# A change to a kernel

A Trainium2 kernel in raw Bass. Each change is traced through the code before it is run; then its result is given, and at the end why.

## The inputs

From the reference program:

~~~python
kernel_name = 'mk_perceiver_d2_seqx_r4_e2bc2f'
~~~

The reference program's inputs, by name, type and shape:

~~~text
x: float32 [1, 256, 512]
ctx_512: float32 [1, 4096, 128]
L0_xattn_Wq: float32 [512, 512]
L0_xattn_Wkv_expand: float32 [1024, 128]
L0_xattn_Wout: float32 [512, 512]
L0_attn_Wq: float32 [512, 1024]
L0_attn_Wk: float32 [512, 2048]
L0_attn_Wv: float32 [512, 2048]
L0_attn_Wb: float32 [512, 16]
L0_attn_Wa: float32 [512, 8]
L0_attn_A_log: float32 [8]
L0_attn_dt_bias: float32 [8]
L0_attn_conv_q_w: float32 [1024, 1, 4]
L0_attn_conv_k_w: float32 [2048, 1, 4]
L0_attn_conv_v_w: float32 [2048, 1, 4]
L0_attn_Wg: float32 [512, 1024]
L0_attn_norm_w: float32 [128]
L0_attn_Wo: float32 [1024, 512]
L0_ffn_gate_w: float32 [64, 512]
L0_ffn_w13: float32 [64, 512, 512]
L0_ffn_w2: float32 [64, 512, 256]
L1_xattn_Wq: float32 [2048, 512]
L1_xattn_w_kc_q: float32 [16, 128, 384]
L1_xattn_w_kc_kv: float32 [16, 128, 128]
L1_xattn_W_qr: float32 [16, 384, 64]
L1_xattn_W_kr: float32 [16, 128, 64]
L1_xattn_Wo: float32 [512, 2048]
L1_attn_mask: int32 [2, 1, 512]
L1_attn_in_proj_w: float32 [8512, 512]
L1_attn_conv_w: float32 [4352, 1, 4]
L1_attn_conv_b: float32 [4352]
L1_attn_A_log: float32 [64]
L1_attn_dt_bias: float32 [64]
L1_attn_D: float32 [64]
L1_attn_norm_w: float32 [4096]
L1_attn_out_proj_w: float32 [512, 4096]
L1_ffn_gate_w: float32 [8, 512]
L1_ffn_w1: float32 [8, 512, 1024]
L1_ffn_w2: float32 [8, 1024, 512]
L1_ffn_w3: float32 [8, 512, 1024]
~~~

## The kernel

This version passes the check below. Parts that the changes do not touch are left out, as marked.

~~~python
from contextlib import ExitStack
import numpy as np
import concourse.bass as bass
from concourse import mybir
F32 = mybir.dt.float32
F32R = mybir.dt.float32r
ACT = mybir.ActivationFunctionType
ALU = mybir.AluOpType
AX_X = mybir.AxisListType.X
P = 128
TOK = 256
TT = TOK // P
D = 512
KT = D // P
# ... lines 15 to 47 left out
class Chain:
    def __init__(self, eng, sem):
        self.eng, self.sem, self.n = eng, sem, 0
# ... lines 51 to 54 left out
    def wait(self):
        self.eng.wait_ge(self.sem, self.n)
    def wait_before_last(self):
        self.eng.wait_ge(self.sem, self.n - 1)
# ... lines 59 to 62 left out
def open_env(nc, ctx, io):
    e = Env()
    e.nc, e.io = nc, io
    def sb(name, shape):
        return ctx.enter_context(nc.sbuf_tensor("sb_" + name, shape, F32))
    e.ps = ctx.enter_context(nc.psum_tensor("banks", [P, 8, 512], F32))
    e.fixed = sb("fixed", [P, C_N])
    e.small = sb("small", [P, S_N])
    e.xres = sb("xres", [P, TT, D])
    e.xnbuf = sb("xnbuf", [P, 2 * TT * D])
    e.xn = e.xnbuf[:, 0:TT * D].rearrange("p (t d) -> p t d", t=TT)
    e.xnT = e.xnbuf[:, TT * D:2 * TT * D].rearrange("p (k t) -> p k t", k=KT)
# ... lines 75 to 83 left out
    e.w_used = ctx.enter_context(nc.semaphore("w_used"))
    e.boot = ctx.enter_context(nc.semaphore("boot"))
    e.n0 = 0
# ... lines 87 to 89 left out
def layer_sems(nc, ctx, tag, names):
    return {n: ctx.enter_context(nc.semaphore(f"{tag}_{n}")) for n in names}
# ... lines 92 to 106 left out
def stream(sp, e, first, count):
    lo = first + RING if first or e.preloaded else 0
    hi = min(first + count + RING, e.slots)
# ... lines 110 to 116 left out
    if turns > 1:
        with sp.Fori(0, turns) as i:
            for u in range(RING):
                sp.wait_ge(e.w_used, i * RING + (lo + u - RING + 1))
# ... lines 121 to 126 left out
def load_slot(sp, e, n, u):
    sp.wait_ge(e.w_used, n - RING + 1)
    sp.dma_start(e.ring[:, u, :], e.io["wall"][n]).then_inc(e.w_in[u], 16)
def slot_in(eng, e, n):
    eng.wait_ge(e.w_in[n % RING], 16 * (n // RING + 1))
    return e.ring[:, n % RING, :]
def ln_vector(dve, e, s):
# ... lines 134 to 142 left out
    for t in range(TT):
        dve.tensor_scalar(e.xn[:, t, :], e.xres[:, t, :], e.mv[:, t, 0:1], e.std[:, t:t + 1],
                          ALU.subtract, ALU.mult).then_inc(s["ln_xn"], 1)
    dve.wait_ge(s["ln_turned"], 1)
    dve.tensor_copy(e.xnT[:, 0:2, :], e.ps[:, 0, :].rearrange("p (k t) -> p k t", k=2)).then_inc(s["ln_done"], 1)
def ln_scalar(act, e, s):
# ... lines 149 to 151 left out
    act.activation(e.xnT[:, 2:4, :], e.ps[:, 1, :].rearrange("p (k t) -> p k t", k=2), ACT.Copy)\
# ... lines 153 to 165 left out
def open_split(sb, scope):
    return [sb(n, [P, 4, KT, P], F32R, scope) for n in ("w_hi", "w_lo")] + \
        [sb(n, [P, KT, TOK], F32R, scope) for n in ("x_hi", "x_lo")]
def tile_of(w, i):
    return w.rearrange("p (k n) -> p k n", k=KT)[:, :, (i % 6) * P:(i % 6 + 1) * P]
def split_x_hi(act, e, s, x_hi):
    act.wait_ge(s["ln_done"], 2)
    act.activation(x_hi[:, :, :], e.xnT[:, :, :], ACT.Copy).then_inc(s["x_hi"], 1)
def split_x_lo(dve, e, s, x_hi, x_lo):
    dve.wait_ge(s["x_hi"], 1)
    dve.tensor_tensor(x_lo[:, :, :], e.xnT[:, :, :], x_hi[:, :, :].bitcast(F32), ALU.subtract).then_inc(s["x_lo"], 1)
def split_w_hi(act, e, s, i, w_hi):
    w = slot_in(act, e, e.n0 + i // 6)
    if i >= 4:
        act.wait_ge(s["tile_mm"], i - 3)
    act.activation(w_hi[:, i % 4, :, :], tile_of(w, i), ACT.Copy).then_inc(s["w_hi"], 1)
def split_w_lo(pool, e, s, i, w_hi, w_lo):
    w = slot_in(pool, e, e.n0 + i // 6)
    pool.wait_ge(s["w_hi"], i + 1)
    pool.tensor_tensor(w_lo[:, i % 4, :, :], tile_of(w, i), w_hi[:, i % 4, :, :].bitcast(F32), ALU.subtract)\
        .then_inc(s["w_lo"], 1)
def project_tile(pe, e, s, i, split):
    w_hi, w_lo, x_hi, x_lo = split
# ... lines 189 to 193 left out
    for k in range(KT):
        out = e.ps[:, i % 4, 0:TOK]
        last = pe.matmul(out, w_hi[:, i % 4, k, :], x_hi[:, k, :], start=(k == 0), stop=False)
        if k == 0 and i and i % 6 == 0:
            last.then_inc(e.w_used, 1)
        pe.matmul(out, w_hi[:, i % 4, k, :], x_lo[:, k, :], start=False, stop=False)
        last = pe.matmul(out, w_lo[:, i % 4, k, :], x_hi[:, k, :], start=False, stop=(k == KT - 1))
# ... lines 201 to 203 left out
def tap_scalar(act, s, i, conv, bank, tap):
    if i >= CR:
        act.wait_ge(s["silu"], i - CR + 1)
    act.activation(conv, bank, ACT.Copy, scale=tap).then_inc(s["tap"], 1)
# ... lines 208 to 228 left out
def layer_l0x(e, first_layer=True):
    nc, ps, fixed = e.nc, e.ps, e.fixed
    NH, HD = 16, 32
    G = 4
    SCALE = float(np.float32(1.0) / np.sqrt(np.float32(HD)))
    n0 = e.n0
    with ExitStack() as ctx:
        def sb(name, shape):
            return ctx.enter_context(nc.sbuf_tensor("l0x_" + name, shape, F32))
        s = layer_sems(nc, ctx, "l0x", LN_SEMS + [
            "k_mm", "v_mm", "q_mm", "kqv", "score_mm", "masked", "top", "prob", "turn_mm", "turned", "o_mm",
            "o_sb", "oT_mm", "oT_sb", "out_mm", "dve_self"])
        ctxT = sb("ctxT", [P, TOK])
        kT = sb("kT", [P, 4, TOK])
        v = sb("v", [P, TT, D])
# ... lines 244 to 248 left out
        o = sb("o", [P, TT, D])
        oT = sb("oT", [P, KT, TOK])
        causal = fixed[:, C_CAUSAL:C_CAUSAL + 2 * P]
        with nc.Block(no_gpsimd_drain=True) as block:
            @block.sync
            def _(sp):
# ... lines 255 to 258 left out
                stream(sp, e, n0, N_L0X)
            @block.tensor
            def _(pe):
                pe.wait_ge(e.boot, 64)
                w = slot_in(pe, e, n0)
# ... lines 264 to 272 left out
                for m in range(4):
                    for k in range(KT):
                        last = pe.matmul(ps[:, 6 + m // 2, (m % 2) * TOK:(m % 2 + 1) * TOK],
                                         w[:, k * D + m * P:k * D + (m + 1) * P], e.xnT[:, k, :],
# ... lines 277 to 279 left out
                pe.nop().then_inc(e.w_used, 1)
                for g in range(4):
                    r = slice(32 * g, 32 * g + 32)
# ... lines 283 to 297 left out
                    last.then_inc(s["turn_mm"], 1)
                    pe.wait_ge(s["turned"], 2 * (g + 1))
                    for m in range(G):
                        h = 4 * m + g
                        hs = slice(HD * h, HD * (h + 1))
# ... lines 303 to 313 left out
                w = slot_in(pe, e, n0 + 1)
                for t in range(TT):
                    for k in range(KT):
                        last = pe.matmul(ps[:, 2 + t, :], oT[:, k, t * P:(t + 1) * P], w[:, k * D:(k + 1) * D],
                                         start=(k == 0), stop=(k == KT - 1))
                    last.then_inc(s["out_mm"], 1)
                pe.wait_ge(s["out_mm"], TT)
                pe.nop().then_inc(e.w_used, 1)
            @block.scalar
            def _(act):
# ... lines 324 to 326 left out
                act.activation(v[:, :, :], ps[:, 4:6, :], ACT.Copy).then_inc(s["kqv"], 1)
                act.wait_ge(s["q_mm"], 1)
                act.activation(qT[:, :, :].rearrange("p a b -> p (a b)"),
                               ps[:, 6:8, :].rearrange("p a b -> p (a b)"), ACT.Copy).then_inc(s["kqv"], 1)
                for g in range(4):
# ... lines 332 to 339 left out
                    act.wait_ge(s["turn_mm"], g + 1)
                    act.activation(pT[:, :, :, :].rearrange("p a b c -> p (a b c)")[:, 1024:1536],
                                   ps[:, 5, :], ACT.Copy)\
                        .then_inc(s["turned"], 1)
            @block.vector
            def _(dve):
# ... lines 346 to 351 left out
                for g in range(4):
                    dve.wait_ge(s["score_mm"], g + 1)
                    if g:
                        dve.wait_ge(s["turn_mm"], g)
# ... lines 356 to 368 left out
                    dve.wait_ge(s["turn_mm"], g + 1)
# ... lines 370 to 383 left out
                for t in range(TT):
                    dve.wait_ge(s["out_mm"], t + 1)
                    me.did(dve.tensor_tensor(e.xres[:, t, :], e.xres[:, t, :], ps[:, 2 + t, :], ALU.add))
        clear_sems(nc, s)
    e.n0 += N_L0X
def layer_moe(e, tag, n_experts, parts, top_k, router_at):
    nc, ps = e.nc, e.ps
    n0 = e.n0
# ... lines 392 to 394 left out
    INNER = 256
    W2 = KT * 2 * INNER
    NV = max(n_experts, 8) + (8 - top_k)
    with ExitStack() as ctx:
        def sb(name, shape, dt=F32):
            return ctx.enter_context(nc.sbuf_tensor(f"{tag}_{name}", shape, dt))
# ... lines 401 to 413 left out
        w2_hi, w2_lo = sb("w2_hi", [P, 2, 2 * D], F32R), sb("w2_lo", [P, 2, 2 * D], F32R)
# ... lines 415 to 426 left out
        def first_hi(act, at):
            b, slot = at[1] % 2, (n0 + at[1]) % RING
            act.wait_ge(e.w_in[slot], at[0] * 16 + 16 * ((n0 + at[1]) // RING + 1))
            if not early(at, 2):
                act.wait_ge(s["first_mm"], count(at, 2, -2))
            act.activation(w1_hi[:, b, :], e.ring[:, slot, 0:W2], ACT.Copy).then_inc(s["w1_hi"], 1)
        def first_lo(dve, at):
            b, slot = at[1] % 2, (n0 + at[1]) % RING
            dve.wait_ge(s["w1_hi"], count(at, 1, 1))
            dve.tensor_tensor(w1_lo[:, b, :], e.ring[:, slot, 0:W2], w1_hi[:, b, :].bitcast(F32), ALU.subtract)\
                .then_inc(s["w1_lo"], 1)
        def second_hi(act, at):
            b, slot = at[1] % 2, (n0 + at[1]) % RING
            if not early(at, 2):
                act.wait_ge(s["second_mm"], count(at, 2, -2))
            act.activation(w2_hi[:, b, :], e.ring[:, slot, W2:SLOT], ACT.Copy).then_inc(s["w2_hi"], 1)
        def second_lo(dve, at):
            b, slot = at[1] % 2, (n0 + at[1]) % RING
            dve.wait_ge(s["w2_hi"], count(at, 1, 1))
            dve.tensor_tensor(w2_lo[:, b, :], e.ring[:, slot, W2:SLOT], w2_hi[:, b, :].bitcast(F32), ALU.subtract)\
                .then_inc(e.w_used, 1)
        def first_half(pe, at):
# ... lines 449 to 452 left out
            for f in range(4):
                out = ps[:, 2 * b + f // 2, (f % 2) * TOK:(f % 2 + 1) * TOK]
                for k in range(KT):
                    w = slice(k * 2 * INNER + f * P, k * 2 * INNER + (f + 1) * P)
# ... lines 457 to 461 left out
        def second_half(pe, at):
            b = at[1] % 2
            pe.wait_ge(s["h_lo"], count(at, 1, 1))
            pe.wait_ge(e.w_used, count(at, 1, n0 + 1))
            if not early(at, 2):
                pe.wait_ge(s["added"], count(at, 2, -2))
            for t in range(TT):
                out, tok = ps[:, 4 + 2 * b + t, :], slice(t * P, (t + 1) * P)
                for k in range(2):
                    w = slice(k * D, (k + 1) * D)
# ... lines 472 to 488 left out
        def inner_hi(act, at):
# ... lines 490 to 493 left out
            act.activation(h_hi[:, b, :, :].rearrange("p k t -> p (k t)"), h[:, b, :], ACT.Copy)\
                .then_inc(s["h_hi"], 1)
        def inner_lo(dve, at):
            b = at[1] % 2
            dve.wait_ge(s["h_hi"], count(at, 1, 1))
            dve.tensor_tensor(h_lo[:, b, :, :].rearrange("p k t -> p (k t)"), h[:, b, :],
                              h_hi[:, b, :, :].rearrange("p k t -> p (k t)").bitcast(F32), ALU.subtract)\
# ... lines 501 to 536 left out
        def all_steps(eng, step):
            for u in range(RING):
                step(eng, (0, u))
            with eng.Fori(1, TURNS - 1) as i:
                for u in range(RING):
                    step(eng, (i, u))
            for u in range(RING):
                step(eng, (TURNS - 1, u))
        with nc.Block(no_gpsimd_drain=True) as block:
            @block.sync
            def _(sp):
                if tag == "l0f":
                    rope_sync(sp, e)
                stream(sp, e, n0, steps)
# ... lines 551 to 568 left out
            def _(act):
# ... lines 570 to 573 left out
                act.activation(x_hi[:, :, :], e.xnT, ACT.Copy).then_inc(s["x_hi"], 1)
# ... lines 575 to 585 left out
            def _(dve):
# ... lines 587 to 591 left out
                dve.tensor_tensor(x_lo[:, :, :], e.xnT, x_hi[:, :, :].bitcast(F32), ALU.subtract)\
# ... lines 593 to 623 left out
                me.did(dve.tensor_tensor(comb[:, :, :], prob[:, :, 0:n_experts], left[:, :, 0:n_experts],
                                         ALU.subtract))
# ... lines 626 to 632 left out
    e.n0 += steps
# ... lines 634 to 666 left out
def layer_l0a(e):
    nc, ps = e.nc, e.ps
    n0 = e.n0
# ... lines 670 to 676 left out
    with ExitStack() as ctx:
        def sb(name, shape, dt=F32, scope=ctx):
            return scope.enter_context(nc.sbuf_tensor("l0a_" + name, shape, dt))
        s = layer_sems(nc, ctx, "l0a", LN_SEMS + SPLIT_SEMS + [
# ... lines 681 to 686 left out
            "sq", "ss_mm", "rms", "rinv", "rb_mm", "gated", "y", "out_mm"])
        big = {i: sb(f"big{i}", [P, 4096]) for i in (0, 1, 3, 4, 5)}
        mid = {i: sb(f"mid{i}", [P, 2048]) for i in (0, 3)}
        with ExitStack() as scope:
            split = open_split(sb, scope)
# ... lines 692 to 723 left out
        S = big[1][:, 2048:4096].rearrange("p (b h d) -> p b h d", b=2, h=NH)
        sq = big[3][:, 0:2048].rearrange("p (h t) -> p h t", h=NH)
        yT = big[3][:, 2048:4096].rearrange("p (h t) -> p h t", h=NH)
# ... lines 727 to 743 left out
        with nc.Block(no_gpsimd_drain=True) as block:
            @block.sync
            def _(sp):
                stream(sp, e, n0, N_L0A)
            @block.tensor
            def _(pe):
# ... lines 750 to 773 left out
                for i in range(TILES):
# ... lines 775 to 778 left out
                    project_tile(pe, e, s, i, split)
                pe.wait_ge(s["silu"], TILES)
                pe.nop().then_inc(e.w_used, 1)
# ... lines 782 to 831 left out
                for h in range(NH):
                    if h >= 2:
                        pe.wait_ge(s["g_sb"], h - 1)
                    for c in range(NC):
                        at = slice(c * P, (c + 1) * P)
# ... lines 837 to 870 left out
                def level_xy(n):
# ... lines 872 to 879 left out
                    for c in range(NC):
                        at = slice(c * P, (c + 1) * P)
# ... lines 882 to 893 left out
                for c in range(NC):
                    at = slice(c * P, (c + 1) * P)
# ... lines 896 to 936 left out
                for t in range(TT):
                    for h in range(NH):
                        w = slot_in(pe, e, n0 + 8 + h // 4)
                        last = pe.matmul(ps[:, 6 + t, :], yT[:, h, t * P:(t + 1) * P],
                                         w[:, (h % 4) * D:(h % 4 + 1) * D], start=(h == 0), stop=(h == NH - 1))
                    last.then_inc(s["out_mm"], 1)
                pe.wait_ge(s["out_mm"], TT)
                for _ in range(2):
                    pe.nop().then_inc(e.w_used, 1)
            @block.scalar
            def _(act):
                me = Chain(act, s["act_self"])
                ln_scalar(act, e, s)
                split_x_hi(act, e, s, split[2])
                for i in range(AHEAD):
                    split_w_hi(act, e, s, i, split[0])
# ... lines 953 to 961 left out
                me.did(act.activation(r_negA, r_negA, ACT.Copy, scale=-1.0))
# ... lines 963 to 965 left out
                for i in range(CONV_TILES):
                    if i + AHEAD < TILES:
                        split_w_hi(act, e, s, i + AHEAD, split[0])
# ... lines 969 to 973 left out
                    act.activation(pad[:, i % CR, 3:3 + TOK], ps[:, i % 4, 0:TOK], ACT.Copy).then_inc(s["tile_ev"], 1)
# ... lines 975 to 982 left out
                for i in range(CONV_TILES, TILES):
                    if i + AHEAD < TILES:
                        split_w_hi(act, e, s, i + AHEAD, split[0])
# ... lines 986 to 988 left out
                    if i == CONV_TILES:
                        act.wait_ge(s["cols_mm"], 1)
                        act.activation(cols[:, 0:112], ps[:, 5, 0:112], ACT.Copy).then_inc(s["cols"], 1)
# ... lines 992 to 994 left out
                def squared(n, bank):
# ... lines 996 to 999 left out
                for h in range(NH):
                    act.wait_ge(s["kt_mm"], h + 1)
                    squared(n, ps[:, h % 2, :])
                    n += 1
                    act.activation(ktm[:, h, :, :].rearrange("p c d -> p (c d)"), ps[:, h % 2, :], ACT.Copy)\
                        .then_inc(s["kt_sb"], 1)
                    if h % 2 == 0:
                        act.wait_ge(s["qt_mm"], h // 2 + 1)
                        squared(n, ps[:, 2 + h // 2 % 2, :])
                        n += 1
                        act.activation(qtm[:, h:h + 2, :, :].rearrange("p h t d -> p (h t d)"),
                                       ps[:, 2 + h // 2 % 2, :], ACT.Copy).then_inc(s["qt_sb"], 1)
# ... lines 1012 to 1014 left out
                for m in range(2 * NC):
                    c, x = divmod(m, 2)
                    act.wait_ge(s["kn_mm"], m + 1)
                    act.activation(keyT[:, 4 * x:4 * x + 4, c * P:(c + 1) * P],
                                   ps[:, x, :].rearrange("p (h r) -> p h r", h=4), ACT.Copy).then_inc(s["kn_sb"], 1)
                for j in range(4):
                    act.wait_ge(s["qn_mm"], j + 1)
                    act.activation(QT[:, 2 * j:2 * j + 2, :].rearrange("p h t -> p (h t)"), ps[:, 2 + j % 2, :],
                                   ACT.Copy).then_inc(s["qn_sb"], 1)
                act.wait_ge(s["scan"], NH)
                for c in range(NC):
                    act.wait_ge(s["kb_mm"], 2 * c + 2)
                    act.activation(KbT[:, 4:8, c * P:(c + 1) * P], ps[:, 5, :].rearrange("p (h r) -> p h r", h=4),
                                   ACT.Copy).then_inc(s["kb_a"], 1)
                for j in range(4):
                    act.wait_ge(s["qc_mm"], j + 1)
                    act.activation(QcT[:, 2 * j:2 * j + 2, :].rearrange("p h t -> p (h t)"), ps[:, j % 2, :],
                                   ACT.Copy).then_inc(s["qc_sb"], 1)
                for n in range(NH, NH * LEVELS):
# ... lines 1034 to 1036 left out
                    act.activation(Y[:, n % 2, :, :].rearrange("p c d -> p (c d)"), ps[:, n % 2, :], ACT.Copy)\
                        .then_inc(s["y_sb"], 1)
                for c in range(NC):
                    for x in range(2):
# ... lines 1041 to 1043 left out
                        act.activation(U[:, 4 * x:4 * x + 4, :].rearrange("p h d -> p (h d)"), ps[:, 2 + x, :],
                                       ACT.Copy).then_inc(s["u_sb"], 1)
                    act.wait_ge(s["o_mm"], c + 1)
                    act.activation(OT[:, :, c * CTOK:(c + 1) * CTOK],
                                   ps[:, 6 + c % 2, :].rearrange("p (h t) -> p h t", h=NH), ACT.Copy)\
# ... lines 1049 to 1056 left out
            def _(pool):
                for i in range(TILES):
                    split_w_lo(pool, e, s, i, *split[0:2])
# ... lines 1060 to 1074 left out
                for c in range(1, NC - 1):
                    for x in range(2):
# ... lines 1077 to 1079 left out
                        hh = slice(4 * x, 4 * x + 4)
# ... lines 1081 to 1083 left out
            def _(dve):
                me = Chain(dve, s["dve_self"])
                ln_vector(dve, e, s)
                split_x_lo(dve, e, s, split[2], split[3])
# ... lines 1088 to 1101 left out
                def rows_end():
# ... lines 1103 to 1106 left out
                    for c in range(NC):
                        at = slice(c * P, (c + 1) * P)
# ... lines 1109 to 1192 left out
                for n in range(NH * LEVELS):
                    l, h = divmod(n, NH)
                    x, xt = (v[:, h, :, :].rearrange("p c d -> p (c d)") for v in (X, XT))
                    if l == 0:
                        dve.wait_ge(s["y_mm"], n + 1)
                        dve.tensor_tensor(x, ident4, ps[:, n % 2, :], ALU.subtract).then_inc(s["x_up"], 1)
                        dve.wait_ge(s["g_mm"], NH)
                        dve.tensor_tensor(xt, ident4, CTm[:, n % 2, :, :].rearrange("p c d -> p (c d)"),
                                          ALU.subtract).then_inc(s["xt_up"], 1)
# ... lines 1202 to 1206 left out
                    if l < LEVELS - 1:
                        dve.wait_ge(s["x_up"], n - NH + 1)
                        dve.tensor_tensor(x, x, ps[:, 2 + n % 2, :], ALU.subtract).then_inc(s["x_up"], 1)
                    dve.tensor_tensor(xt, xt, ps[:, 4 + n % 2, :], ALU.subtract).then_inc(s["xt_up"], 1)
                dve.wait_ge(s["ct"], NH * LEVELS)
                for c in range(NC):
                    for x in range(2):
                        hh = slice(4 * x, 4 * x + 4)
# ... lines 1215 to 1225 left out
                    for x in range(2):
                        hh = slice(4 * x, 4 * x + 4)
# ... lines 1228 to 1237 left out
                dve.scalar_tensor_tensor(out=yT[:, :, :], in0=OT[:, :, :], scalar=small[:, S_ANORM:S_ANORM + 1],
# ... lines 1239 to 1243 left out
                flat = yT[:, :, :].rearrange("p h t -> p (h t)")
                dve.tensor_tensor(flat, flat, ps[:, 2:6, :].rearrange("p a n -> p (a n)"), ALU.mult)\
                    .then_inc(s["y"], 1)
                for t in range(TT):
                    dve.wait_ge(s["out_mm"], t + 1)
                    me.did(dve.tensor_tensor(e.xres[:, t, :], e.xres[:, t, :], ps[:, 6 + t, :], ALU.add))
        clear_sems(nc, s)
    e.n0 += N_L0A
# ... lines 1252 to 1258 left out
def open_rope(e, ctx):
    nc = e.nc
    def sb(name, shape):
        return ctx.enter_context(nc.sbuf_tensor("rope_" + name, shape, F32))
# ... lines 1263 to 1290 left out
def layer_l1x(e):
    nc, ps = e.nc, e.ps
    n0 = e.n0
# ... lines 1294 to 1297 left out
    PAIRS = NH // 2
    with ExitStack() as ctx:
        def sb(name, shape, dt=F32, scope=ctx):
            return scope.enter_context(nc.sbuf_tensor("l1x_" + name, shape, dt))
        s = layer_sems(nc, ctx, "l1x", LN_SEMS + [
            "dve_self", "tables", "kvT_mm", "kvT_hi", "kvT_lo", "kv_hi", "kv_lo", "q_mm", "q_sb", "big_mm", "big_d", "rotated", "qr_mm", "qr_sb",
            "q2_mm", "q2_sb", "cur_in", "cur", "score_mm", "tops", "top", "exp", "turn_mm", "p_hi", "p_lo", "ctx_mm",
            "taken", "take", "rescale", "cT_mm", "cT_sb", "lat_mm", "lat_sb", "out_mm"])
        kvT_hi, kvT_lo = sb("kvT_hi", [P, CTX], F32R), sb("kvT_lo", [P, CTX], F32R)
        kv = sb("kv", [P, CT, 2, P], F32R)
        with ExitStack() as scope:
            rope_q = sb("rope_q", [P, 2, 3, TOK], scope=scope)
            q1 = sb("q1", [P, 2, TOK], scope=scope)
            rc = sb("rc", [P, 3, TOK], scope=scope)
            qr = sb("qr", [64, 2, TOK], scope=scope)
# ... lines 1313 to 1330 left out
        def all_steps(eng, step):
# ... lines 1332 to 1334 left out
            with eng.Fori(1, PAIRS) as i:
# ... lines 1336 to 1338 left out
            last = PAIRS - 1
# ... lines 1340 to 1343 left out
        with nc.Block(no_gpsimd_drain=True) as block:
            @block.sync
            def _(sp):
                sp.dma_start(rope_q[:, :, :, :].rearrange("p a b c -> p (a b c)"), e.io["rope_q"])\
                    .then_inc(s["tables"], 16)
                stream(sp, e, n0, N_L1X)
            @block.tensor
            def _(pe):
# ... lines 1352 to 1361 left out
                def q_of(h):
                    w = head(slot_in(pe, e, n0 + h // 2), h)
                    if h >= 2:
                        pe.wait_ge(s["q_sb"], h - 1)
                    for k in range(KT):
                        last = pe.matmul(ps[:, h % 2, 0:TOK], w[:, L1X_WQ + k * P:L1X_WQ + (k + 1) * P],
                                         e.xnT[:, k, :], start=(k == 0), stop=(k == KT - 1))
                        if k == 0 and used[0]:
                            last.then_inc(e.w_used, 1)
                            used[0] = False
                    last.then_inc(s["q_mm"], 1)
                def big_of(h):
                    w = head(e.ring[:, (n0 + h // 2) % RING, :], h)
# ... lines 1375 to 1382 left out
                def qr_of(h):
                    w = head(e.ring[:, (n0 + h // 2) % RING, :], h)
# ... lines 1385 to 1391 left out
                def q2_of(h):
                    w = head(e.ring[:, (n0 + h // 2) % RING, :], h)
# ... lines 1394 to 1400 left out
                for h in range(NH + 3):
# ... lines 1402 to 1407 left out
                    if h >= 3:
                        if used[0]:
                            pe.wait_ge(s["q2_mm"], h - 3)
                            pe.nop().then_inc(e.w_used, 1)
# ... lines 1412 to 1414 left out
                pe.nop().then_inc(e.w_used, 1)
                pe.wait_ge(s["q2_sb"], NH)
                def score(at, b):
# ... lines 1418 to 1424 left out
                    out, q = ps[:, b, :], slice(qt * P, (qt + 1) * P)
                    k = slice(half * 2048 + b * 512, half * 2048 + (b + 1) * 512)
# ... lines 1427 to 1430 left out
                def turn_group(at, q):
# ... lines 1432 to 1440 left out
                    last.then_inc(s["turn_mm"], 1)
# ... lines 1442 to 1487 left out
                def latent(j):
                    w = slot_in(pe, e, n0 + PAIRS + j // 2)
# ... lines 1490 to 1492 left out
                    for x in range(2):
                        h = 2 * j + x
                        at = 4 * D + (h % 4) * P
# ... lines 1496 to 1498 left out
                def project(j):
                    pe.wait_ge(s["lat_sb"], j + 1)
                    w = slot_in(pe, e, n0 + PAIRS + j // 2)
                    for x in range(2):
                        h = 2 * j + x
                        for t in range(TT):
                            last = pe.matmul(ps[:, 6 + t, :], cx[:, h, t * P:(t + 1) * P],
                                             w[:, (h % 4) * D:(h % 4 + 1) * D], start=(h == 0), stop=(h == NH - 1))
                            if j % 2 == 0 and x == 0 and t == 0 and j:
                                last.then_inc(e.w_used, 1)
                    if j == PAIRS - 1:
                        last.then_inc(s["out_mm"], 1)
                pe.wait_ge(s["take"], TAKE * 4 * PAIRS)
                for j in range(PAIRS + 2):
                    if j < PAIRS:
                        turn_pair(j)
                    if 1 <= j <= PAIRS:
# ... lines 1516 to 1518 left out
                pe.wait_ge(s["out_mm"], 1)
                pe.nop().then_inc(e.w_used, 1)
            @block.scalar
            def _(act):
                for g in range(CT // 4):
                    act.wait_ge(s["kvT_mm"], g + 1)
                    act.activation(kvT_hi[:, g * 512:(g + 1) * 512], ps[:, 2 + g % 6, :], ACT.Copy)\
                        .then_inc(s["kvT_hi"], 1)
                ln_scalar(act, e, s)
                for h in range(NH + 3):
                    if h == 4:
                        act.activation(kv[:, :, 0, :], e.kvr[:, :, :], ACT.Copy).then_inc(s["kv_hi"], 1)
                    if h < NH:
# ... lines 1532 to 1534 left out
                        act.activation(q1[:, h % 2, :], ps[:, h % 2, 0:TOK], ACT.Copy).then_inc(s["q_sb"], 1)
                    if 2 <= h <= NH + 1:
# ... lines 1537 to 1540 left out
                        act.activation(qr[:, x % 2, :], ps[0:64, 4 + x % 2, 0:TOK], ACT.Copy)\
                            .then_inc(s["qr_sb"], 1)
                    if h >= 3:
                        x = h - 3
                        act.wait_ge(s["q2_mm"], x + 1)
                        act.activation(q2T[:, x, :], ps[:, 6 + x % 2, 0:TOK], ACT.Copy).then_inc(s["q2_sb"], 1)
                def hi(at, q):
                    turn, u = at
                    n = (turn * SUBS + u) * 4 + q
                    act.wait_ge(s["turn_mm"], n + 1)
                    if not (isinstance(turn, int) and n < 4):
                        act.wait_ge(s["ctx_mm"], n - 3)
                    act.activation(pT_hi[:, q, :, :].rearrange("p a b -> p (a b)"), ps[:, 4 + q % 2, :], ACT.Copy)\
# ... lines 1554 to 1579 left out
                for j in range(PAIRS):
                    act.wait_ge(s["lat_mm"], j + 1)
                    act.activation(cx[:, 2 * j:2 * j + 2, :].rearrange("p a b -> p (a b)"), ps[:, 2 + j % 2, :],
                                   ACT.Copy).then_inc(s["lat_sb"], 1)
            @block.gpsimd
            def _(pool):
# ... lines 1586 to 1588 left out
                def rest(x):
                    pool.tensor_tensor(cur_lo[:, x, :], cur[:, x, :], cur_hi[:, x, :].bitcast(F32), ALU.subtract)\
# ... lines 1591 to 1596 left out
                with pool.Fori(1, PAIRS) as i:
# ... lines 1598 to 1604 left out
            def _(dve):
                me = Chain(dve, s["dve_self"])
                for g in range(CT // 4):
                    dve.wait_ge(s["kvT_hi"], g + 1)
                    dve.tensor_tensor(kvT_lo[:, g * 512:(g + 1) * 512], ps[:, 2 + g % 6, :],
                                      kvT_hi[:, g * 512:(g + 1) * 512].bitcast(F32), ALU.subtract)\
# ... lines 1611 to 1613 left out
                for h in range(NH):
                    if h == 4:
                        dve.wait_ge(s["kv_hi"], 1)
                        dve.tensor_tensor(kv[:, :, 1, :], e.kvr[:, :, :], kv[:, :, 0, :].bitcast(F32), ALU.subtract)\
# ... lines 1618 to 1656 left out
                def lo(at, q):
                    n = (at[0] * SUBS + at[1]) * 4 + q
                    dve.wait_ge(s["p_hi"], n + 1)
                    dve.tensor_tensor(pT_lo[:, q, :, :].rearrange("p a b -> p (a b)"), ps[:, 4 + q % 2, :],
                                      pT_hi[:, q, :, :].rearrange("p a b -> p (a b)").bitcast(F32), ALU.subtract)\
# ... lines 1662 to 1724 left out
                dve.wait_ge(s["take"], TAKE * 4 * PAIRS)
                for j in range(PAIRS):
                    dve.wait_ge(s["cT_mm"], j + 1)
                    if j >= 2:
                        dve.wait_ge(s["lat_mm"], j - 1)
                    dve.tensor_copy(ccT[:, j % 2, 0:2, :].rearrange("p a b -> p (a b)"), ps[:, j % 2, :])\
                        .then_inc(s["cT_sb"], 1)
                dve.wait_ge(s["out_mm"], 1)
                for t in range(TT):
                    dve.tensor_tensor(e.xres[:, t, :], e.xres[:, t, :], ps[:, 6 + t, :], ALU.add)\
                        .then_inc(s["cT_sb"], 1)
        clear_sems(nc, s)
    e.n0 += N_L1X
def layer_l1a(e):
    nc, ps = e.nc, e.ps
    n0 = e.n0
    NH, HD = 64, 64
    INNER = NH * HD
    F = INNER // P
    CONV_TILES = 2 + F
    ROWS_MIDDLE, ROWS_END = (8, 14, 20), 28
    GROUPS = 8
    GH = NH // GROUPS
    PAIRS = NH // 2
    with ExitStack() as ctx:
        def sb(name, shape, dt=F32, scope=ctx):
            return scope.enter_context(nc.sbuf_tensor("l1a_" + name, shape, dt))
        s = layer_sems(nc, ctx, "l1a", LN_SEMS + SPLIT_SEMS + [
            "tap",
# ... lines 1754 to 1760 stand in the diff
        Bt = sb("Bt", [P, P])
        GT = sb("GT", [P, TT, P])
        L = sb("L", [P, 2, 2, TT, P])
        M = sb("M", [P, 2, 2, TT, P])
        st = sb("st", [P, 512])
        sg = sb("sg", [P, TT, 512])
        y = sb("y", [P, TT, 512])
        dtm = sb("dtm", [P, 3, NH])
        dend = sb("dend", [P, NH])
        ssq = sb("ssq", [P, TT, GROUPS])
# ... lines 1771 to 1777 stand in the diff
        conv = flat[:, 1536:1536 + CR * TOK].rearrange("p (b n) -> p b n", b=CR)
        xf = flat[:, 3072:3072 + 4 * TOK].rearrange("p (b n) -> p b n", b=4)
        r_x, r_a, r_y, r_z, r_e = (flat[0:64, 4096 + i * TOK:4096 + (i + 1) * TOK] for i in range(5))
        r_0 = flat[0:64, 5376:5504]
        r_c = flat[0:64, 5504:5632]
        r_negA = flat[0:64, 5632:5633]
        rowbuf = sb("rowbuf", [64, TOK])
        xsg = sb("xsg", [P, 2, 512])
        junk = e.xn[:, 0, :]
        def taps(i, j):
            return small[:, S_MCONV + 4 * i + j:S_MCONV + 4 * i + j + 1]
        def squares(act, g, me):
            for c in range(TT):
                act.wait_ge(s["y"], 2 * g + c + 1)
                if 2 * g + c:
                    act.wait_ge(s["squared"], 2 * g + c)
                act.activation(junk[:, :], y[:, c, :], ACT.Square, accum_out=ssq[:, c, g:g + 1])\
                    .then_inc(s["squared"], 1)
        with nc.Block(no_gpsimd_drain=True) as block:
            @block.sync
            def _(sp):
                stream(sp, e, n0, N_L1A)
            @block.tensor
            def _(pe):
                ln_tensor(pe, e, s)
                for k in range(KT):
                    last = pe.matmul(ps[0:64, 4, 0:TOK], small[:, S_MDT + 64 * k:S_MDT + 64 * k + 64], e.xnT[:, k, :],
                                     start=(k == 0), stop=(k == KT - 1))
                last.then_inc(s["dt_mm"], 1)
                def turn_x(j):
                    pe.wait_ge(s["silu"], 2 * j + 4)
                    if j >= 2:
                        pe.wait_ge(s["xt_sb"], j - 1)
                    for t in range(TT):
                        for x in range(2):
                            last = pe.transpose(ps[:, 6 + j % 2, t * 256 + x * P:t * 256 + (x + 1) * P],
                                                xf[:, (2 * j + x) % 4, t * P:(t + 1) * P], ident)
                    last.then_inc(s["xt_mm"], 1)
                for i in range(CONV_TILES):
                    project_tile(pe, e, s, i, split)
                    if i >= 8 and i % 2 == 0:
                        turn_x((i - 8) // 2)
                for j in range((CONV_TILES - 8) // 2, F // 2):
                    turn_x(j)
                pe.nop().then_inc(e.w_used, 1)
                for c in range(TT):
                    at = slice(c * P, (c + 1) * P)
# ... lines 1825 to 1841 left out
                def diagonal(q):
                    g = q // 4
                    pe.wait_ge(s["m"], q + 1)
                    if q % 4 == 0:
                        pe.wait_ge(s["xdt"], 2 * g + 2)
                        if g:
                            pe.wait_ge(s["diag_read"], 2 * g)
                    for x in range(2):
                        h = 2 * q + x
                        for c in range(TT):
                            last = pe.matmul(ps[:, 2 + c, (h % GH) * HD:(h % GH + 1) * HD], M[:, q % 2, x, c, :],
                                             xdt[:, c, h * HD:(h + 1) * HD], start=True, stop=True)
                    last.then_inc(s["diag_mm"], 1)
                def gates(g, c):
                    w = slot_in(pe, e, n0 + 6 + g)
# ... lines 1857 to 1859 left out
                    for k in range(KT):
                        last = pe.matmul(ps[:, 5, :], e.xnT[:, k, c * P:(c + 1) * P], w[:, k * 512:(k + 1) * 512],
                                         start=(k == 0), stop=(k == KT - 1))
                        if k == 0 and c == 0 and g:
                            last.then_inc(e.w_used, 1)
                    last.then_inc(s["gate_mm"], 1)
                def state(g):
                    pe.wait_ge(s["xs"], g + 1)
                    if g:
                        pe.wait_ge(s["off_read"], g)
                    pe.matmul(ps[:, 4, :], Bt[:, :], xsg[:, g % 2, :], start=True, stop=True).then_inc(s["st_mm"], 1)
                def off(g):
                    pe.wait_ge(s["st_sb"], g + 1)
                    pe.matmul(ps[:, 4, :], BC[:, 1, P:TOK], st[:, :], start=True, stop=True).then_inc(s["off_mm"], 1)
                def turn_y(g):
                    for c in range(TT):
                        pe.wait_ge(s["y"], 2 * g + c + 1)
                        if g:
                            pe.wait_ge(s["yT"], 2 * g + c - 1)
                        for j in range(4):
                            last = pe.transpose(ps[:, 6 + c, j * P:(j + 1) * P], y[:, c, j * P:(j + 1) * P], ident)
                        last.then_inc(s["turn_mm"], 1)
                decays(0)
                decays(1)
                for g in range(GROUPS):
                    gates(g, 0)
                    for q in range(4 * g, 4 * g + 4):
                        diagonal(q)
                        if q + 2 < PAIRS:
                            decays(q + 2)
                        if q == 4 * g + 1 and g:
                            turn_y(g - 1)
                    gates(g, 1)
# ... lines 1893 to 1908 stand in the diff
                me = Chain(act, s["act_self"])
                ln_scalar(act, e, s)
                split_x_hi(act, e, s, split[2])
                for i in range(AHEAD):
                    split_w_hi(act, e, s, i, split[0])
                def silu(i):
                    act.wait_ge(s["conv"], i + 1)
                    if i >= 6:
                        act.wait_ge(s["xt_mm"], (i - 4) // 2)
                    out = BC[:, i, :] if i < 2 else xf[:, (i - 2) % 4, :]
                    act.activation(out, conv[:, i % CR, :], ACT.Silu, bias=small[:, S_MBIAS + i:S_MBIAS + i + 1])\
                        .then_inc(s["silu"], 1)
                def turned_x(j):
                    act.wait_ge(s["xt_mm"], j + 1)
                    act.activation(xh[:, :, j * 256:(j + 1) * 256], ps[:, 6 + j % 2, :].rearrange("p (t n) -> p t n", t=TT),
                                   ACT.Copy).then_inc(s["xt_sb"], 1)
                me.did(act.activation(r_negA, small[0:64, S_MHEAD:S_MHEAD + 1], ACT.Exp))
                me.wait()
                me.did(act.activation(r_negA, r_negA, ACT.Copy, scale=-1.0))
                softplus_scalar(act, r_a, r_y, s)
                me.wait()
                act.wait_ge(s["pads"], 1)
                done = 0
                for i in range(CONV_TILES):
                    if i + AHEAD < CONV_TILES:
                        split_w_hi(act, e, s, i + AHEAD, split[0])
# ... lines 1935 to 1939 left out
                    act.activation(pad[:, i % CR, 3:3 + TOK], ps[:, i % 4, 0:TOK], ACT.Copy).then_inc(s["tile_ev"], 1)
                    if i >= SILU_LAG:
                        silu(i - SILU_LAG)
                    if i == ROWS_MIDDLE[-1] + 2:
                        act.wait_ge(s["sp_done"], 1)
                        act.activation(r_e, r_z, ACT.Exp, scale=r_negA).then_inc(s["decay"], 1)
                    if i >= 10 and i % 2 == 0:
                        turned_x(done)
                        done += 1
                for i in range(CONV_TILES - SILU_LAG, CONV_TILES):
                    silu(i)
                while done < F // 2:
                    turned_x(done)
                    done += 1
                act.wait_ge(s["gt_mm"], 1)
                act.activation(GT[:, :, :].rearrange("p c n -> p (c n)"), ps[:, 5, 0:TOK], ACT.Copy).then_inc(s["gt_sb"], 1)
                act.activation(Bt[:, :], ps[:, 5, 2 * P:3 * P], ACT.Copy).then_inc(s["gt_sb"], 1)
                act.wait_ge(s["cols_mm"], 1)
                act.activation(dtm[:, :, :].rearrange("p c h -> p (c h)"), ps[:, 4, 0:3 * NH], ACT.Copy)\
                    .then_inc(s["cols"], 1)
                for g in range(GROUPS):
                    for c in range(TT):
                        act.wait_ge(s["gate_mm"], 2 * g + c + 1)
                        if g:
                            act.wait_ge(s["y"], 2 * g + c - 1)
                        act.activation(sg[:, c, :], ps[:, 5, :], ACT.Silu).then_inc(s["gate"], 1)
                        if g and c == 0:
                            squares(act, g - 1, me)
                    act.wait_ge(s["st_mm"], g + 1)
                    if g:
# ... lines 1970 to 1975 stand in the diff
            def _(pool):
                for i in range(CONV_TILES):
                    split_w_lo(pool, e, s, i, *split[0:2])
                pool.wait_ge(s["cols"], 1)
                pool.wait_ge(s["xt_sb"], F // 2)
                for g in range(GROUPS):
                    at, hh = slice(g * 512, (g + 1) * 512), slice(g * GH, (g + 1) * GH)
                    def by_head(ap):
                        return ap.rearrange("p (h d) -> p h d", d=HD)
                    for c in range(TT):
                        pool.tensor_tensor(by_head(xdt[:, c, at]), by_head(xh[:, c, at]),
                                           bcast_last(dtm[:, c, hh], (P, GH, HD)), ALU.mult).then_inc(s["xdt"], 1)
                    pool.wait_ge(s["xdt"], 2 * g + 2)
                    for c in range(TT):
                        pool.tensor_tensor(by_head(xh[:, c, at]), by_head(xh[:, c, at]),
                                           bcast_last(small[:, S_MD + g * GH:S_MD + (g + 1) * GH], (P, GH, HD)),
                                           ALU.mult).then_inc(s["xd"], 1)
                    pool.wait_ge(s["ends"], 4 * g + 4)
                    if g >= 2:
                        pool.wait_ge(s["st_mm"], g - 1)
                    pool.tensor_tensor(by_head(xsg[:, g % 2, :]), by_head(xdt[:, 0, at]),
                                       bcast_last(dend[:, hh], (P, GH, HD)), ALU.mult).then_inc(s["xs"], 1)
            @block.vector
            def _(dve):
                me = Chain(dve, s["dve_self"])
                ln_vector(dve, e, s)
                split_x_lo(dve, e, s, split[2], split[3])
                dve.memset(pad[:, :, :], 0.0).then_inc(s["pads"], 1)
# ... lines 2004 to 2027 left out
                def pair(q):
# ... lines 2029 to 2036 left out
                    if q >= 2:
                        dve.wait_ge(s["diag_mm"], q - 1)
# ... lines 2039 to 2045 left out
                def outputs(g):
                    at, hh = slice(g * 512, (g + 1) * 512), slice(g * GH, (g + 1) * GH)
                    base = 5 * g
                    dve.wait_ge(s["diag_mm"], 4 * g + 4)
                    dve.wait_ge(s["xd"], 2 * g + 2)
                    if g:
                        dve.wait_ge(s["turn_mm"], 2 * g)
                        dve.wait_ge(s["squared"], 2 * g)
                    dve.tensor_tensor(y[:, 0, :], ps[:, 2, :], xh[:, 0, at], ALU.add).then_inc(s["diag_read"], 1)
                    dve.tensor_tensor(xh[:, 1, at], ps[:, 3, :], xh[:, 1, at], ALU.add).then_inc(s["diag_read"], 1)
                    dve.wait_ge(s["gate"], 2 * g + 1)
                    dve.wait_ge(s["diag_read"], 2 * g + 2)
                    dve.tensor_tensor(y[:, 0, :], y[:, 0, :], sg[:, 0, :], ALU.mult).then_inc(s["y"], 1)
                    dve.wait_ge(s["off_mm"], g + 1)
                    dve.tensor_tensor(by_head(y[:, 1, :]), by_head(ps[:, 4, :]), bcast_last(dtm[:, 2, hh], (P, GH, HD)),
                                      ALU.mult).then_inc(s["off_read"], 1)
                    dve.wait_ge(s["off_read"], g + 1)
                    dve.tensor_tensor(y[:, 1, :], y[:, 1, :], xh[:, 1, at], ALU.add).then_inc(s["t_step"], 1)
                    dve.wait_ge(s["t_step"], g + 1)
                    dve.wait_ge(s["gate"], 2 * g + 2)
                    dve.tensor_tensor(y[:, 1, :], y[:, 1, :], sg[:, 1, :], ALU.mult).then_inc(s["y"], 1)
                def turned_y(g):
                    for c in range(TT):
                        dve.wait_ge(s["turn_mm"], 2 * g + c + 1)
                        dve.tensor_tensor(ybuf[:, 4 * g:4 * g + 4, c * P:(c + 1) * P],
                                          ps[:, 6 + c, :].rearrange("p (f n) -> p f n", n=P),
                                          bcast_last(small[:, S_MNORM + 4 * g:S_MNORM + 4 * g + 4], (P, 4, P)),
                                          ALU.mult).then_inc(s["yT"], 1)
                dve.wait_ge(s["cols_mm"], 1)
                for g in range(GROUPS):
                    for q in range(4 * g, 4 * g + 4):
                        pair(q)
                        if q == 4 * g + 2 and g:
                            turned_y(g - 1)
                    outputs(g)
                turned_y(GROUPS - 1)
                dve.wait_ge(s["squared"], 2 * GROUPS)
                me.did(dve.tensor_reduce(rms[:, :], ssq[:, :, :], AX_X, ALU.add))
                me.wait()
                dve.nop().then_inc(s["ln_xn"], 1)
# ... lines 2086 to 2092 stand in the diff
        clear_sems(nc, s)
    e.n0 += N_L1A
def _ktiles(wT):
    k, n = wT.shape
    return wT.reshape(k // P, P, n).transpose(1, 0, 2).reshape(P, -1)
def _slot(*parts):
    out = np.zeros((P, SLOT), np.float32)
    at = 0
    for a in parts:
        out[:a.shape[0], at:at + a.shape[1]] = a
        at += a.shape[1]
    return out
def slots_l0x(i):
    wq = np.asarray(i["L0_xattn_Wq"]).T
    wkv = np.asarray(i["L0_xattn_Wkv_expand"]).T
    wout = np.asarray(i["L0_xattn_Wout"]).T
    return [_slot(_ktiles(wq), wkv), _slot(_ktiles(wout))]
def fixed_columns():
    out = np.zeros((P, C_N), np.float32)
    for r in range(4):
        out[:, C_ID + r * P:C_ID + (r + 1) * P] = np.eye(P)
    a = np.arange(P)
    for l in range(7):
        b = 1 << l
        s, r = a[:, None], a[None, :]
        out[:, C_LEVEL + l * P:C_LEVEL + (l + 1) * P] = \
            (s // (2 * b) == r // (2 * b)) & (s % (2 * b) < b) & (r % (2 * b) >= b)
# ... lines 2120 to 2200 left out
def build_program(nc, io):
    with ExitStack() as ctx:
# ... lines 2203 to 2206 left out
        with ExitStack() as rope:
# ... lines 2208 to 2218 left out
def kernel(**inputs):
# ... lines 2220 to 2230 left out
    io["out"] = nc.dram_tensor("out", (TOK, D), F32, kind="ExternalOutput").ap()
    build_program(nc, io)
    r = run_bass_kernel_spmd(nc, [arrays], core_ids=[0])
    return r.results[0]["out"].reshape(1, TOK, D)
~~~

## The check

Each version is built for the chip and then run in the instruction-level simulator with its race detector on. The run must end, and the outputs must be finite and agree with the reference within bounds. A version can fail by a data race, a semaphore race, a deadlock, NaN or inf, wrong values, a read of memory that it has not written, or a refusal by the build. The simulator fills memory that was never written with NaN and refuses most reads of bytes that still belong to an earlier tile.

## Change 1, to the kernel above

~~~diff
--- before.py
+++ after.py
@@ -1754,7 +1754,7 @@
             "dve_self", "act_self", "dt_mm", "tile_mm", "tile_ev", "pads", "conv", "silu", "xt_mm", "xt_sb", "sp_abs",
             "sp_exp", "sp_done", "decay", "rows", "cols_mm", "cols", "gt_mm", "gt_sb", "btm_sb", "eb_mm", "scan",
             "m", "ends", "xdt", "xd", "xs", "diag_mm", "st_mm", "st_sb", "off_mm", "off_read", "gate_mm", "gate",
-            "t_step", "y", "diag_read", "turn_mm", "yT", "squared", "out_mm"])
+            "t_step", "y", "diag_read", "turn_mm", "yT", "squared", "o_hi", "o_lo", "y_hi", "y_lo", "unit_mm"])
         xh = sb("xh", [P, TT, INNER])
         ybuf = sb("ybuf", [P, F, TOK])
         BC = sb("BC", [P, 2, TOK])
@@ -1771,7 +1771,14 @@
         rms = sb("rms", [P, TT])
         with ExitStack() as scope:
             split = open_split(sb, scope)
-        xdt = sb("xdt", [P, TT, INNER])
+        with ExitStack() as scope:
+            xdt = sb("xdt", [P, TT, INNER], F32, scope)
+        o_hi, o_lo = sb("o_hi", [P, 2, 2, D], F32R), sb("o_lo", [P, 2, 2, D], F32R)
+        y_hi, y_lo = sb("y_hi", [P, 2, 2, TOK], F32R), sb("y_lo", [P, 2, 2, TOK], F32R)
+        UNITS = F // 2
+        def unit_weights(eng, u):
+            w = slot_in(eng, e, n0 + 6 + GROUPS + u // 2)
+            return w[:, (u % 2) * 2 * D:(u % 2 + 1) * 2 * D].rearrange("p (f n) -> p f n", f=2)
         small, ident, ident4 = e.small, e.ident, e.ident4
         flat = ybuf[:, :, :].rearrange("p f t -> p (f t)")
         pad = flat[:, 0:CR * 259].rearrange("p (b n) -> p b n", b=CR)
@@ -1893,16 +1900,23 @@
                     state(g)
                     off(g)
                 turn_y(GROUPS - 1)
-                pe.wait_ge(s["yT"], 2 * GROUPS)
-                for f in range(F):
-                    w = slot_in(pe, e, n0 + 6 + GROUPS + f // 4)
-                    for t in range(TT):
-                        last = pe.matmul(ps[:, t, :], ybuf[:, f, t * P:(t + 1) * P], w[:, (f % 4) * D:(f % 4 + 1) * D],
-                                         start=(f == 0), stop=(f == F - 1))
-                        if f % 4 == 0 and t == 0:
-                            last.then_inc(e.w_used, 1)
-                last.then_inc(s["out_mm"], 1)
-                pe.wait_ge(s["out_mm"], 1)
+                for u in range(UNITS):
+                    pe.wait_ge(s["y_lo"], u + 1)
+                    pe.wait_ge(s["o_lo"], u + 1)
+                    for f in range(2):
+                        for t in range(TT):
+                            at = slice(t * P, (t + 1) * P)
+                            first, end = u == 0 and f == 0, u == UNITS - 1 and f == 1
+                            last = pe.matmul(ps[:, t, :], y_hi[:, u % 2, f, at], o_hi[:, u % 2, f, :], start=first,
+                                             stop=False)
+                            if u % 2 == 0 and f == 0 and t == 0:
+                                last.then_inc(e.w_used, 1)
+                            pe.matmul(ps[:, t, :], y_hi[:, u % 2, f, at], o_lo[:, u % 2, f, :], start=False,
+                                      stop=False)
+                            last = pe.matmul(ps[:, t, :], y_lo[:, u % 2, f, at], o_hi[:, u % 2, f, :], start=False,
+                                             stop=end)
+                    last.then_inc(s["unit_mm"], 1)
+                pe.wait_ge(s["unit_mm"], UNITS)
                 pe.nop().then_inc(e.w_used, 1)
             @block.scalar
             def _(act):
@@ -1970,6 +1984,15 @@
                         act.wait_ge(s["off_mm"], g)
                     act.activation(st[:, :], ps[:, 4, :], ACT.Copy).then_inc(s["st_sb"], 1)
                 squares(act, GROUPS - 1, me)
+                act.wait_ge(s["diag_mm"], PAIRS)
+                act.wait_ge(s["xs"], GROUPS)
+                for u in range(UNITS):
+                    w = unit_weights(act, u)
+                    if u >= 2:
+                        act.wait_ge(s["unit_mm"], u - 1)
+                    act.activation(o_hi[:, u % 2, :, :], w, ACT.Copy).then_inc(s["o_hi"], 1)
+                    act.wait_ge(s["yT"], min(2 * (u // 2 + 1), 2 * GROUPS))
+                    act.activation(y_hi[:, u % 2, :, :], ybuf[:, 2 * u:2 * u + 2, :], ACT.Copy).then_inc(s["y_hi"], 1)
                 act.wait_ge(s["ln_xn"], TT + 1)
                 act.activation(rms[:, :], rms[:, :], ACT.Sqrt, bias=e.eps, scale=1.0 / INNER).then_inc(s["ln_std"], 1)
             @block.gpsimd
@@ -2086,7 +2109,15 @@
                 dve.wait_ge(s["ln_std"], 2)
                 me.did(dve.reciprocal(rms[:, :], rms[:, :]))
                 me.wait()
-                dve.wait_ge(s["out_mm"], 1)
+                for u in range(UNITS):
+                    w = unit_weights(dve, u)
+                    dve.wait_ge(s["o_hi"], u + 1)
+                    dve.tensor_tensor(o_lo[:, u % 2, :, :], w, o_hi[:, u % 2, :, :].bitcast(F32), ALU.subtract)\
+                        .then_inc(s["o_lo"], 1)
+                    dve.wait_ge(s["y_hi"], u + 1)
+                    dve.tensor_tensor(y_lo[:, u % 2, :, :], ybuf[:, 2 * u:2 * u + 2, :],
+                                      y_hi[:, u % 2, :, :].bitcast(F32), ALU.subtract).then_inc(s["y_lo"], 1)
+                dve.wait_ge(s["unit_mm"], UNITS)
                 for t in range(TT):
                     me.did(dve.scalar_tensor_tensor(out=e.xres[:, t, :], in0=ps[:, t, :], scalar=rms[:, t:t + 1],
                                                     in1=e.xres[:, t, :], op0=ALU.mult, op1=ALU.add))
~~~

### Trace

1. The diff, hunk by hunk.
- Semaphores: `out_mm` goes; `o_hi`, `o_lo`, `y_hi`, `y_lo`, `unit_mm` come.
- Allocation: `xdt` moves into a scope that closes at once. `o_hi`, `o_lo`, `y_hi`, `y_lo` follow, as F32R. `unit_weights` indexes ring slots n0+14+u//2.
- PE: the final projection into banks 0 and 1 becomes 16 units of three-term products. It waits on `y_lo` and `o_lo`, and increments `w_used` and `unit_mm`.
- ACT: a 16-unit loop goes after the last `squares` and before the `Sqrt` on `rms`.
- DVE: a 16-unit loop goes after the reciprocal of `rms`, and the wait on `out_mm` becomes a wait on `unit_mm`.

2. Shapes and operands. INNER = 4096, F = 32, UNITS = 16. `unit_weights(u)` takes columns (u%2)*1024 to +1024, viewed as [128, 2, 512]. That matches `o_hi[:, u % 2, :, :]`. `ybuf[:, 2u:2u+2, :]` is [128, 2, 256] and matches `y_hi`. The `hi` tiles are written by ACT in F32R and the `lo` tiles by DVE, and PE reads them as F32R. Each product fills 512 fp32 of one bank. Operand shapes close.

3. Accumulation. `first` is true at u=0, f=0 for each t, and t=0 and t=1 are separate banks. Per the Trainium skill's PSUM page, a starting matmul clears bits only in its own bank. `end` falls on u=15, f=1. Banks 0 and 1 were last used for decays by PE; their DVE readers precede the y path. This closes.

4. `w_used`. The old code incremented at f%4==0, t==0, which is 8 times, then one nop. The new code increments at even u, f=0, t=0: u=0, 2, ..., 14, which is 8 times, then one nop. At u=2 the increment follows in-order completion of the matmuls of u=0 and u=1. Those waited for `o_lo` 1 and 2, so ACT and DVE had finished reading that slot. The counts agree.

5. Memory after the early scope close, in bytes per partition from the base where `split` starts.
- `split`: w_hi and w_lo are 4*4*128*4 = 8192 each, x_hi and x_lo are 4*256*4 = 4096 each, total 24576. It is released.
- `xdt`: 2*4096*4 = 32768, so base+0 to base+32768. It is also released on leaving the new scope.
- `o_hi`, `o_lo`: 2*2*512*4 = 8192 each. `y_hi`, `y_lo`: 2*2*256*4 = 4096 each. Total 24576.
The four new tiles reuse base+0 to base+24576. The ACT loop starts with `act.wait_ge(s["diag_mm"], PAIRS)` and `act.wait_ge(s["xs"], GROUPS)`, covering PE's last read of `xdt` and Pool's last read. Those four tiles close.

6. What is allocated next? The code continues with `rowbuf = sb("rowbuf", [64, TOK])` (1024 bytes) and `xsg = sb("xsg", [P, 2, 512])` (4096 bytes). Before the change they came after the whole live `xdt`. Now `xdt` is released and only 24576 bytes have been taken from its region. `rowbuf` lands at 24576 to 25600 and `xsg` at 25600 to 29696, both inside `xdt`, which ends at 32768. The same release and reuse is what lets the new tiles share the region at all. Unlike them, `xsg` is used while `xdt` is live.

7. Which parts coincide? `xdt[:, 1, :]` covers 16384 to 32768. Group g of c=1 takes 16384 + 2048g: g=4 is 24576 to 26624, g=5 is 26624 to 28672, g=6 is 28672 to 30720. `xsg[:, 0, :]` is 25600 to 27648 and `xsg[:, 1, :]` is 27648 to 29696. Thus `xsg[:, 0]` covers the upper half of group 4 of c=1, heads 36 to 39, and the lower half of group 5.

8. Trips of the Pool loop.
- g=0: `xdt` goes to 0..2048 and 16384..18432, `xsg[:, 0]` to 25600..27648. PE's `state(0)` reads it. No clash yet.
- g=4: Pool writes `xdt` group 4, raising `xdt` to 10. It then waits for `ends` 20 and `st_mm` 3, and writes `xsg[:, 0]` over 25600..26624, where heads 36 to 39 of c=1 sit.
- PE reads those heads in `diagonal(18)` and `diagonal(19)` through `xdt[:, c, h * HD:(h + 1) * HD]`, c=1.

9. Is the Pool write ordered after `diagonal(19)`? `st_mm` 3 is the completion of `state(2)`, long before it. `ends` is raised by DVE, on lines left out. Group 4's pairs end at `pair(19)`, whose printed wait is `dve.wait_ge(s["diag_mm"], q - 1)`, at most 18, meaning `diagonal(17)` finished. `diagonal(19)` itself needs `m` 20 from `pair(19)`. So nothing orders the `xsg` write against the read of heads 38 and 39. The two engines meet in the same bytes.

10. The next trip adds another. At g=5 Pool writes `xdt` group 5 of c=1 over 26624..28672 with no new wait after the `xsg` write of g=4. PE's `state(4)` reads `xsg[:, 0]` at 25600..27648 after `xs` 5. That is unordered too, and `xsg` data would be destroyed.

11. The tail loops. DVE does `dve.nop().then_inc(s["ln_xn"], 1)`, then `dve.wait_ge(s["ln_std"], 2)`, and only after that its unit loop. ACT raises `ln_std` to 2 with the `Sqrt`, which now stands after its own unit loop. The increments inside `ln_scalar` are left out, but a value of 2 before the `Sqrt` would leave the reciprocal unguarded in the passing version.
- ACT: u=0 and u=1 pass; at u=2 it waits for `unit_mm` 1.
- PE: at u=0 it waits for `y_lo` 1.
- DVE: it waits for `ln_std` 2 before the first `o_lo` or `y_lo`.
The cycle ACT, PE, DVE, ACT is closed. That is a hang on every schedule, provided the run reaches it.

12. Weighing. Two faults stand. The `xsg` overlap is met in group 4 of 8, while the simulator is executing the main part of the layer. The cycle is met only after group 7. The unordered pair of step 9 does not depend on a schedule for the detector to see it. The forecast is therefore a data race on the bytes shared by `xdt` and `xsg`, with the hang as the runner-up should the allocation differ or the race be reported only at the end.

Verdict before the run: it fails with a data race (chance of passing: 2 in 100).

### Result

The version failed with a data race.

~~~text
RaceCondition: Single-core race (core 0)
WRITE(l1a_xdt) without proper synchronization with prior op READ(l1a_rowbuf) which is PE instruction #10430, but this WRITE is only synchronized with PE instructions through #10424.
Prior Instruction I-10458 :  PE Matmult out=[dt.float32@banks_set+256:[[4096, 128], [1, 256]]] in=[dt.float32@l1a_rowbuf_set:[[256, 64], [1, 256]], dt.float32@sb_fixed_set+33:[[1857, 64], [0, 128]]] start_tensor_calc=True stop_tensor_calc=True tile_size=(64, 128) tile_position=(0, 0)  update:S[l1a_eb_mm]++1
Current Instruction I-11675 :  PL TensorTensor out=[dt.float32@l1a_xdt_set+6144:[[8192, 128], [1, 512]]] in=[dt.float32@l1a_xh_set+6144:[[8192, 128], [1, 512]], dt.float32@l1a_dtm_set+96:[[192, 128], [1, 8], [0, 64]]] op=AluOpType.mult  update:S[l1a_xdt]++1
~~~

## Trying a fix

Step 6 found it: Pool's write at `l1a_xdt_set+6144` (c=1, g=4) starts at byte 24576, on `rowbuf`, which PE #10430 reads; the write is ordered only through #10424. `rowbuf` and `xsg` need bytes outside both scopes. Step 11's cycle needs the `Sqrt` before ACT's unit loop.

~~~diff
--- before.py
+++ after.py
@@ -1770,4 +1770,6 @@
         ssq = sb("ssq", [P, TT, GROUPS])
         rms = sb("rms", [P, TT])
+        rowbuf = sb("rowbuf", [64, TOK])
+        xsg = sb("xsg", [P, 2, 512])
         with ExitStack() as scope:
             split = open_split(sb, scope)
@@ -1789,6 +1791,4 @@
         r_c = flat[0:64, 5504:5632]
         r_negA = flat[0:64, 5632:5633]
-        rowbuf = sb("rowbuf", [64, TOK])
-        xsg = sb("xsg", [P, 2, 512])
         junk = e.xn[:, 0, :]
         def taps(i, j):
@@ -1985,4 +1985,6 @@
                     act.activation(st[:, :], ps[:, 4, :], ACT.Copy).then_inc(s["st_sb"], 1)
                 squares(act, GROUPS - 1, me)
+                act.wait_ge(s["ln_xn"], TT + 1)
+                act.activation(rms[:, :], rms[:, :], ACT.Sqrt, bias=e.eps, scale=1.0 / INNER).then_inc(s["ln_std"], 1)
                 act.wait_ge(s["diag_mm"], PAIRS)
                 act.wait_ge(s["xs"], GROUPS)
@@ -1994,6 +1996,4 @@
                     act.wait_ge(s["yT"], min(2 * (u // 2 + 1), 2 * GROUPS))
                     act.activation(y_hi[:, u % 2, :, :], ybuf[:, 2 * u:2 * u + 2, :], ACT.Copy).then_inc(s["y_hi"], 1)
-                act.wait_ge(s["ln_xn"], TT + 1)
-                act.activation(rms[:, :], rms[:, :], ACT.Sqrt, bias=e.eps, scale=1.0 / INNER).then_inc(s["ln_std"], 1)
             @block.gpsimd
             def _(pool):
~~~

`rowbuf` and `xsg` now lie below both scopes, so neither `split`, `xdt` nor the four new tiles cover them. The peak is 5120 + 32768 bytes above `rms`. The `Sqrt` needs only `ln_xn` 3, which DVE raises after `squared` 16, so the cycle opens. The risk left is an unseen race in the unit loops, where the counts traced through `unit_mm`, `o_lo` and `y_lo` close. A pass is likely. Chance of passing: 88 in 100.

The patched version passed the check.

The run confirms that the patched version passes; it was not run on a chip. The placement cures the race: nothing that is used while `xdt` is in use shares its bytes, and the late tiles still reuse them afterwards. Nothing of the change is given up; only the `Sqrt` moves earlier. No run tested the placement or the move of the `Sqrt` alone, so step 11's cycle rests on the code. Allocating `rowbuf` and `xsg` inside the second scope, after `xdt`, would serve too.

## Why change 1 failed

The deciding rule, that a released allocation's bytes go to later tiles, comes from the code and the message. Before the change `xdt` stayed allocated, which protected these lines. A chip would be harmed as well (not run): `state(4)` waits for `xs` 5, after this write, and the `decays` calls of g=5 come later; if they read `rowbuf`, as the message indicates, they find `xdt` data.

The trace in hindsight. Steps 5 and 6 decided it: they place `rowbuf` inside the released `xdt`. Step 12 is false on the pair: "bytes shared by `xdt` and `xsg`"; the message names `xdt` and `rowbuf`, a clash that the trace placed but did not follow. The `xsg` overlap of steps 7 to 10 recounts correctly but was not reported by a run; `ends` rests on left-out lines. Step 3's claim about bank readers also rests on left-out lines. Step 11's cycle holds by the code, not run. The pass settles, for the simulator, the reuse behind `diag_mm` and `xs`.

To carry over. When a tile's scope is closed early so that later tiles can reuse its bytes, add up where every following allocation lands, small ones included, and check each against the tile's whole period of use.
